# A change to a kernel

A Trainium2 kernel in Tile for eight cores. Each change is traced through the code before it is run; then its result is given, and at the end why.

## The inputs

From the reference program:

~~~python
kernel_name = 'mk_conv_seq_d2_conv_nchw96_r2_13c71b'
~~~

The reference program's inputs, by name, type and shape, before any split over the cores:

~~~text
x: bfloat16 [16, 48, 32, 32]
L0_conv_fc1_w: bfloat16 [48, 48]
L0_conv_fc1_b: bfloat16 [48]
L0_conv_fc1_s: bfloat16 [48]
L0_conv_fc1_t: bfloat16 [48]
L0_conv_ew: bfloat16 [96, 96]
L0_conv_eb: bfloat16 [96]
L0_conv_es: bfloat16 [96]
L0_conv_et: bfloat16 [96]
L0_conv_fc2_w: bfloat16 [48, 96]
L0_conv_fc2_b: bfloat16 [48]
L0_conv_fc2_s: bfloat16 [48]
L0_conv_fc2_t: bfloat16 [48]
L1_conv_w_f: bfloat16 [192, 96, 3, 3]
L1_conv_b_f: bfloat16 [192]
L1_conv_w_b: bfloat16 [192, 96, 3, 3]
L1_conv_b_b: bfloat16 [192]
L1_conv_w_proj: bfloat16 [48, 96]
L1_conv_gamma: bfloat16 [48]
L1_conv_beta: bfloat16 [48]
~~~

## The kernel

This version passes the check below. Parts that the changes do not touch are left out, as marked.

~~~python
import numpy as np
from concourse import mybir
import concourse.bass as bass
F32 = mybir.dt.float32
BF = mybir.dt.bfloat16
U32 = mybir.dt.uint32
U16 = mybir.dt.uint16
AF = mybir.ActivationFunctionType
OP = mybir.AluOpType
AX = mybir.AxisListType
def input_shard_spec():
    return {"x": (("core_a", "core_b", "hbm"), None, None, None)}
def _consts():
    p = np.arange(128)
    eye = np.eye(128, dtype=np.float32)
    off = {}
    cols = []
    n = 0
    def put(name, a):
        nonlocal n
        off[name] = (n, n + a.shape[1])
        cols.append(a.astype(np.float32))
        n += a.shape[1]
# ... lines 24 to 46 left out
def kernel(tc, ins, outs):
# ... lines 48 to 50 left out
    ET = mybir.EngineType
# ... lines 52 to 54 left out
    idd = [nc.dram_tensor("idx_scratch%d" % i, (2, 4096), BF) for i in range(2)]
    ins = {k: v[tuple(slice(None) for _ in v.shape)] for k, v in ins.items()}
    x = ins["x"]
    with tc.tile_pool(name="c", bufs=1) as cp, tc.tile_pool(name="w", bufs=2) as wp, \
            tc.tile_pool(name="za", bufs=2, space=bass.MemoryType.PSUM) as zap, \
            tc.tile_pool(name="zb", bufs=2, space=bass.MemoryType.PSUM) as zbp, \
            tc.tile_pool(name="pw", bufs=1, space=bass.MemoryType.PSUM) as pw_pool, \
            tc.tile_pool(name="ps", bufs=3, space=bass.MemoryType.PSUM) as pp, \
            tc.manual_schedule(engines={ET.PE, ET.Activation, ET.DVE, ET.Pool, ET.SP}):
        def ps(name):
            return pp.tile([128, 512], F32, name=name, tag="w")
        def psa(name):
            return zap.tile([128, 512], F32, name=name, tag="za")
        def psb(name):
            return zbp.tile([128, 512], F32, name=name, tag="zb")
        act.preload_act_table_set("sqrt_and_others")
        x2 = cp.tile([96, 2, 32, 32], BF, name="x2")
# ... lines 72 to 74 left out
        cb = cp.tile([128, cbn.shape[1]], BF, name="cb")
        fw = cp.tile([48, 48], BF, name="fw")
        cf = cp.tile([128, cfn.shape[1]], F32, name="cf")
        prm = {}
        late = []
        def pcol(name, key, rows, n):
            t_ = cp.tile([128, 1], BF, name="prm_" + name)
            prm[name] = t_
            if len(rows) == 2:
                dve.memset(t_[:], 0.0)
            for r0 in rows:
                sp.dma_start(out=t_[r0:r0 + n], in_=ins[key].unsqueeze(1))
        x1 = cp.tile([128, 32, 2, 34], BF, name="x1")
        hs = cp.tile([128, 32, 2, 34], BF, name="hs")
        WX = cp.tile([128, 3, 4, 128], BF, name="WX")
        WH = cp.tile([128, 3, 4, 128], BF, name="WH")
        BT = cp.tile([128, 2, 8, 128], BF, name="BT")
        WcT = cp.tile([98, 3, 128], BF, name="WcT")
        xw = cp.tile([98, 2, 8, 2, 64], BF, name="xw")
        F = cp.tile([96, 2, 128], BF, name="F")
        PJ = cp.tile([128, 2, 128], BF, name="PJ")
        xn = cp.tile([128, 2, 8, 48], F32, name="xn")
        ysb = cp.tile([128, 2, 16, 32], BF, name="ysb")
        xg = cp.tile([128, 2, 16, 32], BF, name="xg")
        dm = cp.tile([128, 512], BF, name="dm")
        wpj = cp.tile([48, 128], BF, name="wpj")
        snd = cp.tile([128, 2], F32, name="snd")
        mh = cp.tile([128, 1], F32, name="mh")
# ... lines 103 to 112 left out
        ewt = cp.tile([96, 96], BF, name="ewt")
# ... lines 114 to 117 left out
        wraw = cp.tile([128, 4 * 864], BF, name="wraw")
# ... lines 119 to 123 left out
        f2w = cp.tile([48, 96], BF, name="f2w")
# ... lines 125 to 136 left out
        pcol("be", "L1_conv_beta", (0, 64), 48)
        def C(name, rows=slice(None)):
            a, b = off[name]
            return cb[rows, a:b]
        def P(name, n=128):
            return prm[name][0:n]
        I = C("I")
        IF = cf[:, 0:128]
        jcol = cf[:, 128:129]
        CMB = cf[:, 129:257]
        warm = pw_pool.tile([128, 512], F32, name="warm")
        def dummy(k=1, n=208):
            for _ in range(k):
                pe.matmul(warm[:, 0:n], lhsT=dm[:, 0:128], rhs=dm[:, 0:n], start=True, stop=True)
        whl = cp.tile([96, 3, 98], BF, name="whl")
        Cc = wp.tile([112, 64], F32, name="Cc")
# ... lines 153 to 155 left out
        dve.memset(mh[:], -0.5)
        pool.memset(xw[96:98].rearrange("p a b c d -> p (a b c d)").bitcast(U32), 0x3F803F80)
        pool.memset(WcT[:, :, 96:128], 0.0)
        pool.memset(BT[:, :, :, 96:128], 0.0)
        pool.memset(F[:].rearrange("p a b -> p (a b)").bitcast(U32), 0)
        pool.memset(x1[32:64].rearrange("p a b c -> p (a b c)").bitcast(U32), 0x3F003F00)
        pool.memset(PJ[:].rearrange("p a b -> p (a b)").bitcast(U32), 0)
        pool.memset(ysb[96:128].rearrange("p a b c -> p (a b c)").bitcast(U32), 0)
        def pads(t_):
            v_ = t_[:].rearrange("p s b w -> p (s b) w")
            pool.memset(v_[0:128, :, 0:34:33], 0.0)
        dummy(k=22)
        x2v = x2[:].rearrange("c b (wr r) (wc k) -> c b wr r wc k", wr=4, wc=4)
        WR = [(0, 3), (1, 2)]
        def xwcopy(hf, w, fn):
            for b in range(2):
                o_ = xw[0:96, hf, 4 * b:4 * b + 4, w, :].rearrange("p q (r k) -> p r q k", r=8)
                fn(o_, x2v[:, b, WR[hf][w]])
        xwcopy(0, 0, dve.tensor_copy)
        xwcopy(0, 1, act.copy)
        xwcopy(1, 0, pool.tensor_copy)
        xwcopy(1, 1, pool.tensor_copy)
        pads(x1)
        pads(hs)
        weffb = cp.tile([48, 49], F32, name="weffb")
        dve.tensor_scalar(weffb[:, 0:48], fw[:], P("fs", 48), None, OP.mult)
        dve.tensor_scalar(weffb[:, 48:49], P("fb", 48), P("fs", 48), P("ft", 48), OP.mult, OP.add)
        whm = cp.tile([48, 98], BF, name="whm")
# ... lines 184 to 189 left out
        W1T = cp.tile([98, 48], BF, name="W1T")
        act.copy(W1T[:], pw[0:98, 0:48])
        def pair_ap(hf, p, k=98):
            return xw[0:k, hf, p].rearrange("p w n -> p (w n)")
        ss = cp.tile([128, 2, 8], F32, name="ss")
        mx = cp.tile([128, 2, 8], F32, name="mx")
        rn = cp.tile([128, 2, 8], F32, name="rn")
        sqv = cp.tile([128, 2, 8], F32, name="sqv")
        nods, sqs, Dqs, xnTs, Gs = [], [], [], [], [[], []]
        for hf in range(2):
# ... lines 200 to 203 left out
            sq = wp.tile([128, 384], F32, name="sq")
# ... lines 205 to 207 left out
        def norms(hf):
            dve.tensor_reduce(ss[:, hf], sqs[hf][:].rearrange("p (q c) -> p q c", q=8), AX.X, OP.add)
            dve.tensor_scalar(mx[:, hf], ss[:, hf], 1e-24, None, OP.max)
            dve.tensor_scalar(sqv[:, hf], ss[:, hf], 1e24, 1.0, OP.mult, OP.min)
            act.activation(mx[:, hf], mx[:, hf], AF.Sqrt)
            Dq = wp.tile([128, 8, 64], BF, name="Dq")
            pool.tensor_tensor(Dq[:], C("I2").unsqueeze(1).to_broadcast([128, 8, 64]),
                               sqv[:, hf].unsqueeze(2).to_broadcast([128, 8, 64]), OP.mult)
            Dqs.append(Dq)
        def normalize(hf):
            dve.reciprocal(rn[:, hf], mx[:, hf])
            for j in range(2):
                q = slice(4 * j, 4 * j + 4)
                dve.tensor_tensor(xn[:, hf, q], nods[hf][:, q], rn[:, hf, q].unsqueeze(2).to_broadcast([128, 4, 48]), OP.mult)
        def transp(hf):
            xnT = [[wp.tile([128, 4, 64], F32, name="xnT%d%d" % (j, w)) for w in range(2)] for j in range(2)]
            for j in range(2):
                pts = [(psa, psb)[j]("pt") for w in range(2)]
                for p in range(4):
                    for w in range(2):
                        r = slice(64 * w, 64 * w + 64)
                        ptv = pts[w][:, 0:256].rearrange("p (q n) -> p q n", q=4)
                        pe.matmul(ptv[64 * w:64 * w + 48, p], lhsT=xn[r, hf, 4 * j + p, :], rhs=IF[r, r], start=True, stop=True)
                for w in range(2):
                    r = slice(64 * w, 64 * w + 48)
                    (act.copy if w == 0 or hf == 1 else dve.tensor_copy)(
                        xnT[j][w][r], pts[w][r, 0:256].rearrange("p (q n) -> p q n", q=4))
            xnTs.append(xnT)
        def gram_pre(hf, j):
            G = (ps, psb)[hf]("G")
            Gv = G[:, 0:256].rearrange("p (q m) -> p q m", q=4)
            pe.matmul(Gv, lhsT=I, rhs=C("NEG").unsqueeze(1).to_broadcast([128, 4, 64]), start=True, stop=False, skip_group_check=True)
            Gs[hf].append(Gv)
        def gram_dq(hf, j):
            pe.matmul(Gs[hf][j], lhsT=C("BO"), rhs=Dqs[hf][:, 4 * j:4 * j + 4], start=False, stop=False, skip_group_check=True)
        def gram(hf, j):
            for p in range(4):
                for w in range(2):
                    a = xnTs[hf][j][w][64 * w:64 * w + 48, p]
                    pe.matmul(Gs[hf][j][64 * w:64 * w + 64, p], lhsT=a, rhs=a, start=False, stop=True, skip_group_check=True)
        esb = cp.tile([96, 1], F32, name="esb")
        pe1 = ps("pe1")
        eT = cp.tile([48, 3, 96], F32, name="eT")
        wc = cp.tile([96, 3, 49], F32, name="wc")
        bA = cp.tile([96, 1], F32, name="bA")
        for j in range(2):
            pe.matmul(pe1[0:48, j * 96:j * 96 + 96], lhsT=ewt[:, 48 * j:48 * j + 48], rhs=I[0:96, 0:96], start=True, stop=True)
        dummy(k=12)
# ... lines 256 to 259 left out
        esf = cp.tile([96, 1], F32, name="esf")
# ... lines 261 to 264 left out
        transp(0)
        pe2 = ps("pe2")
        for j in range(3):
            pe.matmul(pe2[0:96, 49 * j:49 * j + 49], lhsT=eT[:, j], rhs=weffb[:], start=True, stop=True)
        act.activation(wc[:].rearrange("p a b -> p (a b)"), pe2[0:96, 0:147], AF.Identity, scale=esf[:])
        act.preload_act_table_set("gelu_and_others")
# ... lines 271 to 273 left out
        normalize(1)
        dummy(k=3)
        gram(0, 0)
        gram(0, 1)
        pool.tensor_copy(whl[:, :, 0:48], wc[:, :, 0:48])
        pool.tensor_tensor(whl[:, :, 48:96], wc[:, :, 0:48], whl[:, :, 0:48], OP.subtract)
        pool.tensor_tensor(bA[:], wc[:, 2, 48:49], esb[:], OP.add)
        for j in (0, 2):
            pool.tensor_copy(whl[:, j, 96:97], bA[:])
            pool.tensor_tensor(whl[:, j, 97:98], bA[:], whl[:, j, 96:97], OP.subtract)
        ibs, v8s, i8s = [], [], []
        OH1 = cp.tile([128, 8, 512], BF, name="OH1")
        idxB = cp.tile([128, 2, 8, 512], BF, name="idxB")
        Ds = [None, None]
        idxTs = [None, None]
        for hf in range(2):
            v8s.append(cp.tile([128, 8, 8], F32, name="v8_%d" % hf))
            i8s.append(cp.tile([128, 8, 8], U32, name="i8_%d" % hf))
        def topk(hf, p, lag=1):
            if p < 8:
                dve.max(v8s[hf][:, p], Gs[hf][p // 4][:, p % 4])
            if p >= lag:
                dve.max_index(i8s[hf][:, p - lag], v8s[hf][:, p - lag], Gs[hf][(p - lag) // 4][:, (p - lag) % 4])
        def indices(hf):
            ib = wp.tile([128, 64], BF, name="ib")
            dve.tensor_copy(ib[:], i8s[hf][:].rearrange("p a b -> p (a b)"))
            pi = psa("pi")
            for w in range(2):
                r = slice(64 * w, 64 * w + 64)
                pe.matmul(pi[r, 0:64], lhsT=ib[r, :], rhs=I[r, r], start=True, stop=True)
            idxT = wp.tile([128, 64], BF, name="idxT")
            (dve.tensor_copy if hf == 0 else act.copy)(idxT[:], pi[:, 0:64])
            sp.dma_start(out=idd[hf][:, :].rearrange("w (q n) -> (w q) n", n=64), in_=idxT[:])
            idxTs[hf] = idxT
        def idx_bcast(hf, p0, p1):
            for w in range(2):
                srcd = idd[hf][w:w + 1, 512 * p0:512 * p1].to_broadcast([64, 512 * (p1 - p0)])
                sp.dma_start(out=idxB[64 * w:64 * w + 64, hf, p0:p1].rearrange("p a b -> p (a b)"), in_=srcd)
        def make_D(hf):
            D = wp.tile([128, 8, 64], BF, name="D")
            dve.tensor_tensor(D[:], idxTs[hf][:].unsqueeze(1).to_broadcast([128, 8, 64]),
                              C("MK").rearrange("p (a b) -> p a b", a=8), OP.mult)
            Ds[hf] = D
        pf = [None]
        def fc2_weights():
            f2s = cp.tile([48, 96], BF, name="f2s")
            pool.tensor_scalar(f2s[:], f2w[:], P("s2", 48), None, OP.mult)
            pf = psa("pf")
            pe.matmul(pf[0:96, 0:48], lhsT=f2s[:], rhs=I[0:48, 0:48], start=True, stop=True)
            act.copy(F[:, 0, 0:48], pf[0:96, 0:48])
            act.copy(F[:, 1, 64:112], pf[0:96, 0:48])
        be2 = cp.tile([112, 1], F32, name="be2")
        def proj_weights():
            pj = ps("pj")
            pe.matmul(pj[:, 0:48], lhsT=wpj[:], rhs=C("IH")[0:48, 0:48], start=True, stop=True)
            act.copy(PJ[0:48, 0, 0:48], pj[0:48, 0:48])
            act.copy(PJ[64:112, 0, 64:112], pj[64:112, 0:48])
            act.copy(PJ[0:48, 1, 64:112], pj[0:48, 0:48])
            act.copy(PJ[64:112, 1, 0:48], pj[64:112, 0:48])
        pls = {}
        def lstm_mm(i):
            xh, kw = divmod(i, 3)
            pl = psa("pl")
            for g in range(4):
                o0 = g * 864 + xh * 432
                sc = ("IH" if g != 2 else "I") if xh == 0 else ("IQ" if g != 2 else "IH")
                for d in range(2):
                    r = slice(64 * d, 64 * d + 48)
                    src = wraw[r, o0:o0 + 432].rearrange("p (i k) -> p i k", k=9)[:, :, 3 + kw]
                    pe.matmul(pl[r, g * 48:g * 48 + 48], lhsT=src, rhs=C(sc)[r, 64 * d:64 * d + 48], start=True, stop=True)
            pls[i] = pl
        def lstm_ev(i):
            xh, kw = divmod(i, 3)
            Wd = (WX, WH)[xh]
            plv = pls[i][:, 0:192].rearrange("p (g o) -> p g o", g=4)
            act.copy(Wd[0:48, kw, :, 0:48], plv[0:48])
            act.copy(Wd[64:112, kw, :, 64:112], plv[64:112])
        for i in range(3):
            lstm_mm(i)
            lstm_ev(i)
            dummy(k=2)
        for p in range(10):
            topk(0, p, 2)
        pe3 = psb("pe3")
        for j in range(3):
            pe.matmul(pe3[0:98, 96 * j:96 * j + 96], lhsT=whl[:, j], rhs=I[0:96, 0:96], start=True, stop=True)
        act.copy(WcT[:, :, 0:96], pe3[0:98, 0:288].rearrange("p (a b) -> p a b", a=3))
        transp(1)
        def half_ops(hf, modes):
            ops = []
            st = {}
            def add(eng, cost, fn, *a):
                ops.append((eng, cost, fn, a))
            hm = wp.tile([96, 2, 8, 64], BF, name="hm")
            gs = wp.tile([96, 2, 512], BF, name="gs")
            bts = {}
            def bt_mm(q):
                pb = (psa, ps)[hf]("pbt")
                for p in range(4):
                    pe.matmul(pb[:, p * 96:p * 96 + 96], lhsT=pair_ap(hf, 4 * q + p, 96), rhs=WcT[0:96, 1, 0:96], start=True, stop=True)
                bts[q] = pb
            def bt_ev(q):
                act.copy(BT[:, hf, 4 * q:4 * q + 4, 0:96], bts[q][:, 0:384].rearrange("p (a b) -> p a b", a=4))
            def self_mm(w):
                pself = (psb, ps)[hf]("pself")
                pe.matmul(pself[:].rearrange("p (q n) -> p q n", q=8), lhsT=WcT[:, 2], rhs=xw[:, hf, :, w], start=True, stop=True)
                st["self", w] = pself
            def self_ev(w):
                act.activation(gs[:, w], st["self", w][0:96, :], AF.Gelu)
            def oh_mm(p):
                pb = (psa, ps)[hf]("pbc")
                pe.matmul(pb[:], lhsT=C("SEL")[:, 128 * p:128 * p + 128], rhs=Ds[hf][:].rearrange("p a b -> p (a b)"), start=True, stop=True)
                st["pbc", p] = pb
            def oh_ev(p):
                if modes[p] == "P":
                    OH = wp.tile([128, 512], BF, name="OH", bufs=4)
                    dve.tensor_scalar(OH[:], st["pbc", p][:], jcol, None, OP.is_equal)
                elif modes[p] == "S":
                    OH = wp.tile([128, 512], BF, name="OH", bufs=4)
                    dve.tensor_scalar(OH[:], idxB[:, hf, p], jcol, None, OP.is_equal)
                else:
                    OH = OH1[:, p]
                    pool.tensor_scalar(OH, idxB[:, hf, p], jcol, None, OP.is_equal)
                st["OH", p] = OH
            def a_mm(p, w):
                if p < 8:
                    pg = ps("pg")
                    pe.matmul(pg[:].rearrange("p (k n) -> p k n", k=8), lhsT=WcT[:, 0],
                              rhs=xw[:, hf, p, w].unsqueeze(1).to_broadcast([98, 8, 64]),
                              start=True, stop=False, skip_group_check=True)
                    st["pg", p, w] = pg
            def g_mm(p, w):
                if p < 8:
                    r = slice(64 * w, 64 * w + 64)
                    pe.matmul(st["pg", p, w][:], lhsT=BT[r, hf, p], rhs=st["OH", p][r, :], start=False, stop=True, skip_group_check=True)
            def gelu(p, w):
                if p % 2 == 0 and w == 0:
                    st["gl", p // 2] = wp.tile([96, 2, 2, 512], BF, name="gl")
                act.activation(st["gl", p // 2][:, p % 2, w], st["pg", p, w][0:96, :], AF.Gelu)
            def tree(p0, n, lvl):
                gl = st["gl", p0 // 2][:, p0 % 2:p0 % 2 + n].rearrange("p a b n -> p (a b) n")
                if lvl == 0:
                    t1 = st["t1"] = wp.tile([96, 2 * n, 256], BF, name="t1_%d" % n)
                    dve.tensor_tensor(t1[:], gl[:, :, 0:256], gl[:, :, 256:512], OP.max)
                elif lvl == 1:
                    t1 = st["t1"]
                    t2 = st["t2"] = wp.tile([96, 2 * n, 128], BF, name="t2_%d" % n)
                    dve.tensor_tensor(t2[:], t1[:, :, 0:128], t1[:, :, 128:256], OP.max)
                else:
                    hmv = hm[:, :, p0:p0 + n].rearrange("p w a n -> p a w n")
                    if lvl == 2:
                        t3 = st["t2"][:].rearrange("p (a b) n -> p a b n", a=n)
                        dve.tensor_tensor(hmv, t3[:, :, :, 0:64], t3[:, :, :, 64:128], OP.max)
                    else:
                        dve.tensor_tensor(hm[:, :, p0:p0 + n], hm[:, :, p0:p0 + n],
                                          gs[:].rearrange("p w (q n) -> p w q n", q=8)[:, :, p0:p0 + n], OP.max)
            def fc2(sw, b):
                qs = slice(4 * b, 4 * b + 4)
                for k in range(2):
                    w = k ^ sw
                    if b == 0:
                        st["po", sw, k] = (psa if hf == 0 and sw == 0 else ps)("po")
                    o_ = st["po", sw, k][:, 256 * b:256 * b + 256].rearrange("p (q n) -> p q n", q=4)
                    pe.matmul(o_, lhsT=C("R")[0:48, 128 * k:128 * k + 128],
                              rhs=xw[0:48, hf, qs, w], start=(b == 0), stop=False, skip_group_check=True)
                    pe.matmul(o_, lhsT=F[:, k], rhs=hm[:, w, qs], start=False, stop=True, skip_group_check=True)
            def fc2_ev(sw, k, b):
                wr = WR[hf][k ^ sw]
                rows = slice(64 * k, 64 * k + 48)
                src = st["po", sw, k][rows, 256 * b:256 * b + 256].rearrange("p (q r k) -> p r q k", q=4, r=8)
                if k == 0:
                    dst = x1[rows, 8 * wr:8 * wr + 8, b, 1:33]
                    dst = dst.rearrange("p r (q k) -> p r q k", q=4)
                    act.activation(dst, src, AF.Identity, bias=be2[rows])
                else:
                    s0 = 31 - 8 * wr
                    dst = x1[rows, s0 - 7:s0 + 1, b, 1:33][:, ::-1]
                    dst = dst.rearrange("p r (q k) -> p r q k", q=4)
                    dve.tensor_scalar(dst, src, be2[rows], None, OP.add)
            ev_cost = {0: 358, 1: 392}
            for q in range(2):
                add("pe", 0, bt_mm, q)
                add("act", 371, bt_ev, q)
            for w in range(2):
                add("pe", 0, self_mm, w)
                add("act", 478, self_ev, w)
            return locals()
        def run(ops):
            for eng, cost, fn, a in ops:
                fn(*a)
        H0 = half_ops(0, "PPPPSSSS")
        H = H0
        indices(0)
        idx_bcast(0, 4, 8)
        make_D(0)
        dummy(k=3)
        for q in range(2):
            H["bt_mm"](q)
            H["bt_ev"](q)
        H["a_mm"](0, 0)
        H["a_mm"](0, 1)
        for p in (0, 1):
            H["oh_mm"](p)
        for w in range(2):
            H["self_mm"](w)
            H["self_ev"](w)
        H["oh_ev"](0)
        H["oh_ev"](1)
        H["g_mm"](0, 0)
        H["g_mm"](0, 1)
        H["a_mm"](1, 0)
        for p in range(8):
            if p + 2 < 4:
                H["oh_mm"](p + 2)
            H["gelu"](p, 0)
            H["g_mm"](p + 1, 0)
            H["a_mm"](p + 1, 1)
            H["gelu"](p, 1)
            H["g_mm"](p + 1, 1)
            if p + 2 < 8:
                H["oh_ev"](p + 2)
                H["a_mm"](p + 2, 0)
            if p in (2, 4, 6):
# ... lines 497 to 507 left out
            dummy(k=4)
            if p in (1, 3, 5):
                for l in range(4):
                    H["tree"](p - 1, 2, l)
            if p == 3:
                dve.tensor_scalar(be2[:], P("b2", 112), P("s2", 112), P("t2", 112), OP.mult, OP.add)
            if p in (4, 5):
                for k in range(2):
                    topk(1, 2 * (p - 4) + k)
            if p in (6, 7):
                for l in range(4):
                    H["tree"](p, 1, l)
            if p == 6:
                H["fc2"](0, 0)
        for k in range(2):
            H["fc2_ev"](0, k, 0)
        H["fc2"](0, 1)
        for k in range(2):
            H["fc2_ev"](0, k, 1)
        H1 = half_ops(1, "PPPSGSGS")
        q1 = []
        def add1(eng, cost, name, *a):
            q1.append((eng, cost, H1[name], a))
        def pair_idx():
            indices(1)
            idx_bcast(1, 3, 8)
        for p in range(4, 9):
            q1.append(("dve", 266, topk, (1, p)))
            if p in (5, 7):
                add1("pe", 200, "bt_mm", (p - 5) // 2)
                add1("act", 371, "bt_ev", (p - 5) // 2)
        q1.append(("dve", 102, pair_idx, ()))
        add1("pe", 215, "self_mm", 0)
        add1("act", 478, "self_ev", 0)
        q1.append(("dve", 335, make_D, (1,)))
        add1("pe", 215, "self_mm", 1)
        add1("act", 478, "self_ev", 1)
        add1("pe", 215, "oh_mm", 0)
        add1("dve", 658, "oh_ev", 0)
        for p in (4, 6):
            q1.append(("pool", 0, H1["oh_ev"], (p,)))
        for w in range(2):
            add1("pe", 215, "a_mm", 0, w)
        for w in range(2):
            add1("pe", 215, "g_mm", 0, w)
        add1("pe", 215, "oh_mm", 1)
        add1("dve", 658, "oh_ev", 1)
        for p in range(8):
            for w in range(2):
                add1("act", 478, "gelu", p, w)
                add1("pe", 215, "a_mm", p + 1, w)
                add1("pe", 215, "g_mm", p + 1, w)
            if p == 0:
                add1("pe", 215, "oh_mm", 2)
                add1("dve", 658, "oh_ev", 2)
            elif p in (1, 3, 5):
                add1("dve", 263, "oh_ev", p + 2)
            if p % 2 == 0 and p >= 2:
                for l in range(4):
                    add1("dve", (602, 335, 202, 202)[l], "tree", p - 2, 2, l)
            if p == 6:
                add1("pe", 440, "fc2", 0, 0)
        for l in range(4):
            add1("dve", (602, 335, 202, 202)[l], "tree", 6, 2, l)
        for k in range(2):
            add1(("act", "dve")[k], (358, 392)[k], "fc2_ev", 0, k, 0)
        add1("pe", 0, "fc2", 0, 1)
        for k in range(2):
            add1(("act", "dve")[k], (358, 392)[k], "fc2_ev", 0, k, 1)
        n8 = len(q1)
        for hx in (H0,):
            for b in range(2):
                q1.append(("pe", 440, hx["fc2"], (1, b)))
                for k in range(2):
                    q1.append((("act", "dve")[k], (358, 392)[k], hx["fc2_ev"], (1, k, b)))
        add1("pe", 0, "fc2", 1, 0)
        add1("pe", 0, "fc2", 1, 1)
        for b in range(2):
            for k in range(2):
                add1(("act", "dve")[k], (358, 392)[k], "fc2_ev", 1, k, b)
        done = [0]
        def fill(ba, bd, bp=450):
            a = d = e = 0
            while done[0] < len(q1):
                eng, cost, fn, ar = q1[done[0]]
                if eng == "act":
                    if a + cost > ba:
                        return
                    a += cost
                elif eng == "dve":
                    if d + cost > bd:
                        return
                    d += cost
                elif eng == "pe":
                    if e + cost > bp:
                        return
                    e += cost
                fn(*ar)
                done[0] += 1
        st6 = cp.tile([112, 4, 6], F32, name="st6")
        yp = None
        BW = "p (b w) -> p b w"
        GORD = "figo"
        GW = {"i": 0, "f": 1, "g": 2, "o": 3}
        za = {}
        zb = {}
        def xpart(u, part):
            if part == 0:
                za[u] = zap.tile([128, 2, 3, 64], F32, name="za", tag="za")
            elif u % 4 == 0:
                zb[u // 4] = zbp.tile([128, 8, 64], F32, name="zb", tag="zb")
            for gi in ((0, 1), (2, 3))[part]:
                if gi < 3:
                    o_ = za[u][:, :, gi]
                    st_ = gi == 0
                else:
                    o_ = zb[u // 4][:, 2 * (u % 4):2 * (u % 4) + 2]
                    st_ = u % 4 == 0
                for kw in (1, 0, 2):
                    pe.matmul(o_.rearrange("p s (b w) -> p s b w", b=2), lhsT=WX[0:112, kw, GW[GORD[gi]]],
                              rhs=x1[0:112, 2 * u:2 * u + 2, :, kw:kw + 32], start=(kw == 1 and st_), stop=False, skip_group_check=True)
        def proj(t):
            nonlocal yp
            s = t - 16
            if s % 4 == 0:
                yp = ps("yp")
            yv = yp[:, 64 * (s % 4):64 * (s % 4) + 64].rearrange("p (b w) -> p b w", b=2)
            pe.matmul(yv, lhsT=PJ[0:112, 0], rhs=hs[0:112, t, :, 1:33], start=True, stop=False, skip_group_check=True)
            pe.matmul(yv, lhsT=PJ[0:112, 1], rhs=hs[0:112, 31 - t, :, 1:33], start=False, stop=True, skip_group_check=True)
        def yevac(t):
            s = t - 16
            act.copy(ysb[0:112, :, s - 3:s + 1, :].rearrange("p b s w -> p s b w"),
                     yp[0:112, 0:256].rearrange("p (s b w) -> p s b w", s=4, b=2))
            dve.bn_stats(st6[:, s // 4], yp[0:112, 0:256])
        xpart(0, 0)
        xpart(0, 1)
        for t in range(32):
            if t == 8:
                while done[0] < n8:
                    fill(1e9, 1e9, 1e9)
# ... lines 648 to 651 left out
            if t > 0:
                for gi in range(4):
                    for kw in range(3):
                        pe.matmul((z[:, gi] if gi < 3 else zo).rearrange(BW, b=2), lhsT=WH[0:112, kw, GW[GORD[gi]]], rhs=hs[0:112, t - 1, :, kw:kw + 32],
                                  start=False, stop=(kw == 2), skip_group_check=True)
            u = t // 2 + 1
            if u < 16 and u != 4:
                xpart(u, t % 2)
            if t > 16:
                proj(t - 1)
            dummy(k=5 if t >= 8 else 3)
            fig = wp.tile([112, 3, 64], F32, name="fig")
            og = wp.tile([112, 64], F32, name="og")
            act.activation(fig[:], z[0:112], AF.Tanh)
            act.activation(og[:], zo[0:112], AF.Tanh)
            vv = wp.tile([112, 64], F32, name="vv")
            uu = wp.tile([112, 64], F32, name="uu")
            dve.scalar_tensor_tensor(vv[:], fig[:, 0], 1.0, Cc[:], OP.add, OP.mult)
            dve.scalar_tensor_tensor(uu[:], fig[:, 1], 1.0, fig[:, 2], OP.add, OP.mult)
            Cc = wp.tile([112, 64], F32, name="Cc")
            dve.scalar_tensor_tensor(Cc[:], vv[:], 0.5, uu[:], OP.mult, OP.add)
            fill(480, 400)
            th = wp.tile([112, 64], F32, name="th")
            act.activation(th[:], Cc[:], AF.Tanh, scale=0.5)
            dve.scalar_tensor_tensor(hs[0:112, t, :, 1:33], og[:].rearrange(BW, b=2), 1.0, th[:].rearrange(BW, b=2), OP.add, OP.mult)
            fill(760, 700)
            if t > 16 and t % 4 == 0:
                yevac(t - 1)
            if t == 2:
                proj_weights()
            if t == 12:
                pool.memset(xg[32:64].rearrange("p b s w -> p (b s w)").bitcast(U32), 0)
                pool.memset(xg[96:128].rearrange("p b s w -> p (b s w)").bitcast(U32), 0)
                for b in range(2):
                    pool.tensor_copy(xg[0:112, b], x1[0:112, 16:32, b, 1:33])
        proj(31)
        yevac(31)
        mv = cp.tile([112, 2], F32, name="mv")
        dve.bn_aggr(mv[:], st6[:])
        msq = cp.tile([112, 1], F32, name="msq")
        dve.tensor_tensor(msq[:], mv[:, 0:1], mv[:, 0:1], OP.mult)
        dve.tensor_copy(snd[0:112, 0:1], mv[:, 0:1])
        dve.tensor_tensor(snd[0:112, 1:2], mv[:, 1:2], msq[:], OP.add)
        ally = cp.tile([128, 8, 1024], BF, name="ally")
        allx = cp.tile([128, 8, 1024], BF, name="allx")
        alls = cp.tile([128, 8, 2], F32, name="alls")
# ... lines 698 to 704 left out
        ssum = cp.tile([128, 2], F32, name="ssum")
# ... lines 706 to 708 left out
        gst = cp.tile([128, 2], F32, name="gst")
        dve.tensor_copy(gst[:], pst[:, 0:2])
        va = cp.tile([128, 4], F32, name="va")
# ... lines 712 to 715 left out
        sb = cp.tile([128, 2], F32, name="sb")
        dve.tensor_tensor(sb[:, 0:1], va[:, 2:3], P("ga"), OP.mult)
        dve.tensor_tensor(va[:, 3:4], sb[:, 0:1], gst[:, 0:1], OP.mult)
        dve.tensor_tensor(sb[:, 1:2], P("be"), va[:, 3:4], OP.subtract)
        ov = out.rearrange("(r b) c h w -> c r b (h w)", r=8)
        for r in range(8):
            yr = wp.tile([112, 1024], BF, name="yr")
            act.activation(yr[:], ally[0:112, r], AF.Relu, scale=sb[0:112, 0:1], bias=sb[0:112, 1:2])
            fr = wp.tile([112, 2, 16, 32], BF, name="fr")
# ... lines 725 to 732 left out
~~~

## The check

Each version is built for the chip and then run in the instruction-level simulator with its race detector on. The run must end, and the outputs must be finite and agree with the reference within bounds. A version can fail by a data race, a semaphore race, a deadlock, NaN or inf, wrong values, a read of memory that it has not written, or a refusal by the build. The simulator fills memory that was never written with NaN and refuses most reads of bytes that still belong to an earlier tile. Tile gives a tile its slot at its first write; tiles of one tag take their slots in the order in which the code first writes them, while other ready work may be reordered; a deadlock over slots is found when the kernel is built.

## Change 1, to the kernel above

~~~diff
--- before.py
+++ after.py
@@ -88,8 +88,8 @@
         hs = cp.tile([128, 32, 2, 34], BF, name="hs")
         WX = cp.tile([128, 3, 4, 128], BF, name="WX")
         WH = cp.tile([128, 3, 4, 128], BF, name="WH")
-        BT = cp.tile([128, 2, 8, 128], BF, name="BT")
-        WcT = cp.tile([98, 3, 128], BF, name="WcT")
+        BT = cp.tile([128, 2, 8, 96], BF, name="BT")
+        WcT = cp.tile([98, 2, 96], BF, name="WcT")
         xw = cp.tile([98, 2, 8, 2, 64], BF, name="xw")
         F = cp.tile([96, 2, 128], BF, name="F")
         PJ = cp.tile([128, 2, 128], BF, name="PJ")
@@ -155,8 +155,6 @@
         dve.memset(snd[:], 0.0)
         dve.memset(mh[:], -0.5)
         pool.memset(xw[96:98].rearrange("p a b c d -> p (a b c d)").bitcast(U32), 0x3F803F80)
-        pool.memset(WcT[:, :, 96:128], 0.0)
-        pool.memset(BT[:, :, :, 96:128], 0.0)
         pool.memset(F[:].rearrange("p a b -> p (a b)").bitcast(U32), 0)
         pool.memset(x1[32:64].rearrange("p a b c -> p (a b c)").bitcast(U32), 0x3F003F00)
         pool.memset(PJ[:].rearrange("p a b -> p (a b)").bitcast(U32), 0)
@@ -278,7 +276,7 @@
         pool.tensor_copy(whl[:, :, 0:48], wc[:, :, 0:48])
         pool.tensor_tensor(whl[:, :, 48:96], wc[:, :, 0:48], whl[:, :, 0:48], OP.subtract)
         pool.tensor_tensor(bA[:], wc[:, 2, 48:49], esb[:], OP.add)
-        for j in (0, 2):
+        for j in (0,):
             pool.tensor_copy(whl[:, j, 96:97], bA[:])
             pool.tensor_tensor(whl[:, j, 97:98], bA[:], whl[:, j, 96:97], OP.subtract)
         ibs, v8s, i8s = [], [], []
@@ -355,31 +353,25 @@
         for p in range(10):
             topk(0, p, 2)
         pe3 = psb("pe3")
-        for j in range(3):
+        for j in range(2):
             pe.matmul(pe3[0:98, 96 * j:96 * j + 96], lhsT=whl[:, j], rhs=I[0:96, 0:96], start=True, stop=True)
-        act.copy(WcT[:, :, 0:96], pe3[0:98, 0:288].rearrange("p (a b) -> p a b", a=3))
+        act.copy(WcT[:], pe3[0:98, 0:192].rearrange("p (a b) -> p a b", a=2))
         transp(1)
         def half_ops(hf, modes):
             ops = []
             st = {}
             def add(eng, cost, fn, *a):
                 ops.append((eng, cost, fn, a))
-            hm = wp.tile([96, 2, 8, 64], BF, name="hm")
-            gs = wp.tile([96, 2, 512], BF, name="gs")
+            hm = wp.tile([96, 8, 2, 64], BF, name="hm")
+            hmT = wp.tile([128, 8, 96], BF, name="hmT")
             bts = {}
             def bt_mm(q):
                 pb = (psa, ps)[hf]("pbt")
                 for p in range(4):
-                    pe.matmul(pb[:, p * 96:p * 96 + 96], lhsT=pair_ap(hf, 4 * q + p, 96), rhs=WcT[0:96, 1, 0:96], start=True, stop=True)
+                    pe.matmul(pb[:, p * 96:p * 96 + 96], lhsT=pair_ap(hf, 4 * q + p, 96), rhs=WcT[0:96, 1], start=True, stop=True)
                 bts[q] = pb
             def bt_ev(q):
-                act.copy(BT[:, hf, 4 * q:4 * q + 4, 0:96], bts[q][:, 0:384].rearrange("p (a b) -> p a b", a=4))
-            def self_mm(w):
-                pself = (psb, ps)[hf]("pself")
-                pe.matmul(pself[:].rearrange("p (q n) -> p q n", q=8), lhsT=WcT[:, 2], rhs=xw[:, hf, :, w], start=True, stop=True)
-                st["self", w] = pself
-            def self_ev(w):
-                act.activation(gs[:, w], st["self", w][0:96, :], AF.Gelu)
+                act.copy(BT[:, hf, 4 * q:4 * q + 4], bts[q][:, 0:384].rearrange("p (a b) -> p a b", a=4))
             def oh_mm(p):
                 pb = (psa, ps)[hf]("pbc")
                 pe.matmul(pb[:], lhsT=C("SEL")[:, 128 * p:128 * p + 128], rhs=Ds[hf][:].rearrange("p a b -> p (a b)"), start=True, stop=True)
@@ -395,38 +387,47 @@
                     OH = OH1[:, p]
                     pool.tensor_scalar(OH, idxB[:, hf, p], jcol, None, OP.is_equal)
                 st["OH", p] = OH
-            def a_mm(p, w):
-                if p < 8:
-                    pg = ps("pg")
-                    pe.matmul(pg[:].rearrange("p (k n) -> p k n", k=8), lhsT=WcT[:, 0],
-                              rhs=xw[:, hf, p, w].unsqueeze(1).to_broadcast([98, 8, 64]),
-                              start=True, stop=False, skip_group_check=True)
-                    st["pg", p, w] = pg
-            def g_mm(p, w):
-                if p < 8:
-                    r = slice(64 * w, 64 * w + 64)
-                    pe.matmul(st["pg", p, w][:], lhsT=BT[r, hf, p], rhs=st["OH", p][r, :], start=False, stop=True, skip_group_check=True)
-            def gelu(p, w):
-                if p % 2 == 0 and w == 0:
-                    st["gl", p // 2] = wp.tile([96, 2, 2, 512], BF, name="gl")
-                act.activation(st["gl", p // 2][:, p % 2, w], st["pg", p, w][0:96, :], AF.Gelu)
+            def ag_mm(p, h):
+                if p >= 8:
+                    return
+                pg = ps("pg")
+                ns = 5 - h
+                pgv = pg[:, 0:96 * ns].rearrange("p (s o) -> p s o", s=ns)
+                pe.matmul(pgv, lhsT=pair_ap(hf, p), rhs=WcT[:, 0].unsqueeze(1).to_broadcast([98, ns, 96]),
+                          start=True, stop=False, skip_group_check=True)
+                for k in range(ns):
+                    for w in range(2):
+                        r = slice(64 * w, 64 * w + 64)
+                        kk = 4 * h + k
+                        lhs = C("I2")[r] if k == 4 else st["OH", p][r, 64 * kk:64 * kk + 64]
+                        pe.matmul(pgv[r, k], lhsT=lhs, rhs=BT[r, hf, p], start=False, stop=True, skip_group_check=True)
+                st["pg", p, h] = pgv
+            def gelu(p, h):
+                if p % 2 == 0 and h == 0:
+                    st["gl", p // 2] = wp.tile([128, 2, 9, 96], BF, name="gl")
+                act.activation(st["gl", p // 2][:, p % 2, (0, 5)[h]:(5, 9)[h]], st["pg", p, h], AF.Gelu)
             def tree(p0, n, lvl):
-                gl = st["gl", p0 // 2][:, p0 % 2:p0 % 2 + n].rearrange("p a b n -> p (a b) n")
+                gl = st["gl", p0 // 2][:, p0 % 2:p0 % 2 + n]
+                o_ = hmT[:, p0:p0 + n]
                 if lvl == 0:
-                    t1 = st["t1"] = wp.tile([96, 2 * n, 256], BF, name="t1_%d" % n)
-                    dve.tensor_tensor(t1[:], gl[:, :, 0:256], gl[:, :, 256:512], OP.max)
+                    t1 = st["t1"] = wp.tile([128, n, 4, 96], BF, name="t1_%d" % n)
+                    dve.tensor_tensor(t1[:], gl[:, :, 0:4], gl[:, :, 5:9], OP.max)
                 elif lvl == 1:
                     t1 = st["t1"]
-                    t2 = st["t2"] = wp.tile([96, 2 * n, 128], BF, name="t2_%d" % n)
-                    dve.tensor_tensor(t2[:], t1[:, :, 0:128], t1[:, :, 128:256], OP.max)
+                    t2 = st["t2"] = wp.tile([128, n, 2, 96], BF, name="t2_%d" % n)
+                    dve.tensor_tensor(t2[:], t1[:, :, 0:2], t1[:, :, 2:4], OP.max)
+                elif lvl == 2:
+                    t2 = st["t2"]
+                    dve.tensor_tensor(o_, t2[:, :, 0], t2[:, :, 1], OP.max)
                 else:
-                    hmv = hm[:, :, p0:p0 + n].rearrange("p w a n -> p a w n")
-                    if lvl == 2:
-                        t3 = st["t2"][:].rearrange("p (a b) n -> p a b n", a=n)
-                        dve.tensor_tensor(hmv, t3[:, :, :, 0:64], t3[:, :, :, 64:128], OP.max)
-                    else:
-                        dve.tensor_tensor(hm[:, :, p0:p0 + n], hm[:, :, p0:p0 + n],
-                                          gs[:].rearrange("p w (q n) -> p w q n", q=8)[:, :, p0:p0 + n], OP.max)
+                    dve.tensor_tensor(o_, o_, gl[:, :, 4], OP.max)
+            def hm_mm(b, p0=0, p1=4):
+                if p0 == 0:
+                    st["hp", b] = (psb if hf == 0 else ps)("hp")
+                for p in range(p0, p1):
+                    pe.matmul(st["hp", b][0:96, 128 * p:128 * p + 128], lhsT=hmT[:, 4 * b + p], rhs=I, start=(p == 0), stop=True, skip_group_check=True)
+            def hm_ev(b):
+                act.copy(hm[:, 4 * b:4 * b + 4], st["hp", b][0:96].rearrange("p (a w n) -> p a w n", a=4, w=2))
             def fc2(sw, b):
                 qs = slice(4 * b, 4 * b + 4)
                 for k in range(2):
@@ -436,7 +437,7 @@
                     o_ = st["po", sw, k][:, 256 * b:256 * b + 256].rearrange("p (q n) -> p q n", q=4)
                     pe.matmul(o_, lhsT=C("R")[0:48, 128 * k:128 * k + 128],
                               rhs=xw[0:48, hf, qs, w], start=(b == 0), stop=False, skip_group_check=True)
-                    pe.matmul(o_, lhsT=F[:, k], rhs=hm[:, w, qs], start=False, stop=True, skip_group_check=True)
+                    pe.matmul(o_, lhsT=F[:, k], rhs=hm[:, qs, w], start=False, stop=True, skip_group_check=True)
             def fc2_ev(sw, k, b):
                 wr = WR[hf][k ^ sw]
                 rows = slice(64 * k, 64 * k + 48)
@@ -451,12 +452,6 @@
                     dst = dst.rearrange("p r (q k) -> p r q k", q=4)
                     dve.tensor_scalar(dst, src, be2[rows], None, OP.add)
             ev_cost = {0: 358, 1: 392}
-            for q in range(2):
-                add("pe", 0, bt_mm, q)
-                add("act", 371, bt_ev, q)
-            for w in range(2):
-                add("pe", 0, self_mm, w)
-                add("act", 478, self_ev, w)
             return locals()
         def run(ops):
             for eng, cost, fn, a in ops:
@@ -470,29 +465,22 @@
         for q in range(2):
             H["bt_mm"](q)
             H["bt_ev"](q)
-        H["a_mm"](0, 0)
-        H["a_mm"](0, 1)
         for p in (0, 1):
             H["oh_mm"](p)
-        for w in range(2):
-            H["self_mm"](w)
-            H["self_ev"](w)
         H["oh_ev"](0)
         H["oh_ev"](1)
-        H["g_mm"](0, 0)
-        H["g_mm"](0, 1)
-        H["a_mm"](1, 0)
+        H["ag_mm"](0, 0)
+        H["ag_mm"](0, 1)
+        H["ag_mm"](1, 0)
         for p in range(8):
             if p + 2 < 4:
                 H["oh_mm"](p + 2)
             H["gelu"](p, 0)
-            H["g_mm"](p + 1, 0)
-            H["a_mm"](p + 1, 1)
+            H["ag_mm"](p + 1, 1)
             H["gelu"](p, 1)
-            H["g_mm"](p + 1, 1)
             if p + 2 < 8:
                 H["oh_ev"](p + 2)
-                H["a_mm"](p + 2, 0)
+                H["ag_mm"](p + 2, 0)
             if p in (2, 4, 6):
                 lstm_ev(2 + p // 2)
             if p == 0:
@@ -505,105 +493,80 @@
                 lstm_mm(3 + p // 2)
             if p == 4:
                 fc2_weights()
-            dummy(k=4)
+            dummy(k=3)
             if p in (1, 3, 5):
                 for l in range(4):
                     H["tree"](p - 1, 2, l)
             if p == 3:
                 dve.tensor_scalar(be2[:], P("b2", 112), P("s2", 112), P("t2", 112), OP.mult, OP.add)
             if p in (4, 5):
-                for k in range(2):
-                    topk(1, 2 * (p - 4) + k)
-            if p in (6, 7):
+                for k in range(4):
+                    topk(1, 4 * (p - 4) + k)
+            if p == 6:
+                topk(1, 8)
                 for l in range(4):
                     H["tree"](p, 1, l)
-            if p == 6:
-                H["fc2"](0, 0)
+                H["hm_mm"](0)
+                H["hm_ev"](0)
+            if p == 7:
+                for l in range(4):
+                    H["tree"](p, 1, l)
+                H["hm_mm"](1, 0, 3)
+        H["hm_mm"](1, 3, 4)
+        H["hm_ev"](1)
+        H["fc2"](0, 0)
         for k in range(2):
             H["fc2_ev"](0, k, 0)
         H["fc2"](0, 1)
         for k in range(2):
             H["fc2_ev"](0, k, 1)
         H1 = half_ops(1, "PPPSGSGS")
-        q1 = []
-        def add1(eng, cost, name, *a):
-            q1.append((eng, cost, H1[name], a))
+        peq = [[] for _ in range(40)]
+        slB = [[] for _ in range(40)]
+        slA = [[] for _ in range(40)]
+        def H1f(name, *a):
+            return lambda: H1[name](*a)
         def pair_idx():
             indices(1)
             idx_bcast(1, 3, 8)
-        for p in range(4, 9):
-            q1.append(("dve", 266, topk, (1, p)))
-            if p in (5, 7):
-                add1("pe", 200, "bt_mm", (p - 5) // 2)
-                add1("act", 371, "bt_ev", (p - 5) // 2)
-        q1.append(("dve", 102, pair_idx, ()))
-        add1("pe", 215, "self_mm", 0)
-        add1("act", 478, "self_ev", 0)
-        q1.append(("dve", 335, make_D, (1,)))
-        add1("pe", 215, "self_mm", 1)
-        add1("act", 478, "self_ev", 1)
-        add1("pe", 215, "oh_mm", 0)
-        add1("dve", 658, "oh_ev", 0)
-        for p in (4, 6):
-            q1.append(("pool", 0, H1["oh_ev"], (p,)))
-        for w in range(2):
-            add1("pe", 215, "a_mm", 0, w)
-        for w in range(2):
-            add1("pe", 215, "g_mm", 0, w)
-        add1("pe", 215, "oh_mm", 1)
-        add1("dve", 658, "oh_ev", 1)
+            make_D(1)
+        T1 = 1
+        slB[0] += [pair_idx]
+        peq[0] += [H1f("bt_mm", 0)]
+        slA[0] += [H1f("bt_ev", 0)]
+        peq[1] += [H1f("oh_mm", 0), H1f("bt_mm", 1)]
+        slB[1] += [H1f("bt_ev", 1)]
+        slA[1] += [H1f("oh_ev", 0), H1f("oh_ev", 4), H1f("oh_ev", 6)]
+        t0 = 2
         for p in range(8):
-            for w in range(2):
-                add1("act", 478, "gelu", p, w)
-                add1("pe", 215, "a_mm", p + 1, w)
-                add1("pe", 215, "g_mm", p + 1, w)
-            if p == 0:
-                add1("pe", 215, "oh_mm", 2)
-                add1("dve", 658, "oh_ev", 2)
-            elif p in (1, 3, 5):
-                add1("dve", 263, "oh_ev", p + 2)
+            t = t0 + p
+            peq[t] += [H1f("ag_mm", p, 0), H1f("ag_mm", p, 1)]
+            if p < 2:
+                peq[t] += [H1f("oh_mm", p + 1)]
+            slB[t] += [H1f("gelu", p, 0)]
+            slA[t] += [H1f("gelu", p, 1)]
+            if p in (0, 1, 2, 4, 6):
+                slA[t] += [H1f("oh_ev", p + 1)]
             if p % 2 == 0 and p >= 2:
-                for l in range(4):
-                    add1("dve", (602, 335, 202, 202)[l], "tree", p - 2, 2, l)
+                slA[t] += [H1f("tree", p - 2, 2, 0)]
+                slB[t + 1] += [H1f("tree", p - 2, 2, 1)]
+                slA[t + 1] += [H1f("tree", p - 2, 2, 2), H1f("tree", p - 2, 2, 3)]
             if p == 6:
-                add1("pe", 440, "fc2", 0, 0)
-        for l in range(4):
-            add1("dve", (602, 335, 202, 202)[l], "tree", 6, 2, l)
-        for k in range(2):
-            add1(("act", "dve")[k], (358, 392)[k], "fc2_ev", 0, k, 0)
-        add1("pe", 0, "fc2", 0, 1)
-        for k in range(2):
-            add1(("act", "dve")[k], (358, 392)[k], "fc2_ev", 0, k, 1)
-        n8 = len(q1)
-        for hx in (H0,):
-            for b in range(2):
-                q1.append(("pe", 440, hx["fc2"], (1, b)))
-                for k in range(2):
-                    q1.append((("act", "dve")[k], (358, 392)[k], hx["fc2_ev"], (1, k, b)))
-        add1("pe", 0, "fc2", 1, 0)
-        add1("pe", 0, "fc2", 1, 1)
+                peq[t] += [H1f("hm_mm", 0)]
+                slA[t] += [H1f("hm_ev", 0)]
+        t = t0 + 7
+        for f in (lambda: H0["fc2"](1, 0), lambda: H0["fc2"](1, 1)):
+            peq[16] += [f]
         for b in range(2):
             for k in range(2):
-                add1(("act", "dve")[k], (358, 392)[k], "fc2_ev", 1, k, b)
-        done = [0]
-        def fill(ba, bd, bp=450):
-            a = d = e = 0
-            while done[0] < len(q1):
-                eng, cost, fn, ar = q1[done[0]]
-                if eng == "act":
-                    if a + cost > ba:
-                        return
-                    a += cost
-                elif eng == "dve":
-                    if d + cost > bd:
-                        return
-                    d += cost
-                elif eng == "pe":
-                    if e + cost > bp:
-                        return
-                    e += cost
-                fn(*ar)
-                done[0] += 1
+                (slA if b else slB)[16] += [lambda b=b, k=k: H0["fc2_ev"](1, k, b)]
+        endq = [H1f("tree", 6, 2, l) for l in range(4)]
+        endq += [H1f("fc2", 0, 0), H1f("fc2_ev", 0, 0, 0), H1f("fc2_ev", 0, 1, 0), H1f("hm_mm", 1), H1f("hm_ev", 1),
+                 H1f("fc2", 0, 1), H1f("fc2_ev", 0, 0, 1), H1f("fc2_ev", 0, 1, 1)]
+        peq[12] += [H1f("fc2", 1, 0), H1f("fc2", 1, 1)]
+        for b in range(2):
+            for k in range(2):
+                (slA if b else slB)[12] += [H1f("fc2_ev", 1, k, b)]
         st6 = cp.tile([112, 4, 6], F32, name="st6")
         yp = None
         BW = "p (b w) -> p b w"
@@ -643,8 +606,12 @@
         xpart(0, 1)
         for t in range(32):
             if t == 8:
-                while done[0] < n8:
-                    fill(1e9, 1e9, 1e9)
+                for tt in range(8, 11):
+                    for f in peq[tt] + slB[tt] + slA[tt]:
+                        f()
+                    peq[tt], slB[tt], slA[tt] = [], [], []
+                for f in endq:
+                    f()
                 xpart(4, 0)
                 xpart(4, 1)
             z = za[t // 2][:, t % 2]
@@ -659,6 +626,8 @@
                 xpart(u, t % 2)
             if t > 16:
                 proj(t - 1)
+            for f in peq[t]:
+                f()
             dummy(k=5 if t >= 8 else 3)
             fig = wp.tile([112, 3, 64], F32, name="fig")
             og = wp.tile([112, 64], F32, name="og")
@@ -670,16 +639,18 @@
             dve.scalar_tensor_tensor(uu[:], fig[:, 1], 1.0, fig[:, 2], OP.add, OP.mult)
             Cc = wp.tile([112, 64], F32, name="Cc")
             dve.scalar_tensor_tensor(Cc[:], vv[:], 0.5, uu[:], OP.mult, OP.add)
-            fill(480, 400)
+            for f in slB[t]:
+                f()
             th = wp.tile([112, 64], F32, name="th")
             act.activation(th[:], Cc[:], AF.Tanh, scale=0.5)
             dve.scalar_tensor_tensor(hs[0:112, t, :, 1:33], og[:].rearrange(BW, b=2), 1.0, th[:].rearrange(BW, b=2), OP.add, OP.mult)
-            fill(760, 700)
+            for f in slA[t]:
+                f()
             if t > 16 and t % 4 == 0:
                 yevac(t - 1)
             if t == 2:
                 proj_weights()
-            if t == 12:
+            if t == 14:
                 pool.memset(xg[32:64].rearrange("p b s w -> p (b s w)").bitcast(U32), 0)
                 pool.memset(xg[96:128].rearrange("p b s w -> p (b s w)").bitcast(U32), 0)
                 for b in range(2):
~~~

### Trace

1. The diff in order.
 - `BT` narrows to [128,2,8,96] and `WcT` to [98,2,96]; both pad memsets go.
 - The `whl` bias loop covers only j=0; `pe3` takes two blocks (192 columns).
 - `half_ops`: `hm` is re-laid as [96,8,2,64]; `gs`, `self_mm` and `self_ev` go; `hmT` [128,8,96] comes in.
 - `a_mm` and `g_mm` become `ag_mm(p,h)` with pixel rows on partitions, five or four blocks of 96 columns in a `ps` bank; `gl` is [128,2,9,96].
 - `tree` is rewritten; `hm_mm` and `hm_ev` are new, their PSUM from `psb` (half 0) or `ps` (half 1).
 - The half 0 loop is reordered and all of `topk(1, ...)` moves into it.
 - `q1`/`fill` become fixed lists `peq[t]`, `slB[t]`, `slA[t]` and `endq`, so `pair_idx` runs at `slB[0]`.
 - The `xg` work moves from t=12 to t=14.

2. Are the shrunken weights fully written? `act.copy(WcT[:], pe3[0:98, 0:192]...)` fills 98 x 2 x 96. `bt_ev` fills all 96 columns of `BT[:, hf, 4q:4q+4]` for q=0,1. `ag_mm` reads `WcT[:, 0]` and `BT[r, hf, p]`, both wholly inside that. The pads have no reader left. Rows 96:98 of `whl` for j=1 are written in lines that are left out; the `pe3` loop already read them before, and `bt_mm` uses only rows 0:96.

3. Does `ag_mm` fit one bank and accumulate properly? For h=0, ns=5 gives 480 fp32 columns; for h=1, 384. The first matmul covers all 128 partitions and 96*ns columns with start=True. The later ones write `pgv[r, k]`, 64 partitions by 96 columns, with start=False, so each adds where the bits are set. Operands: K=64 on rows r for `C("I2")[r]`, the one-hot slice and `BT[r]`. The contraction rows of lhsT and rhs agree, and the output is on the same r. Block k=4 with I2 adds BT of the pixel itself, which stands in for the old self term. `_consts` is partly left out; I2's use in `Dq` as [128,64] agrees with this shape.

4. Does the max tree cover the nine slots? h=0 fills slots 0:5 (neighbours 0..3 and self at 4), h=1 fills 5:9. Level 0 takes 0:4 against 5:9, level 1 halves 4 to 2, level 2 halves 2 to 1, and level 3 takes slot 4. All nine are used once. Then `hm_mm` multiplies `hmT[:, 4b+p]` [128,96] by I to give [96,128] per p, which is 512 columns for four; `hm_ev` views this as (a w n), matching `hm[:, 4b:4b+4]`. start=True only at p=0 clears the bank's bits, and the other three overwrite clear columns.

5. Could the half 0 `hp` tiles find no `psb` slot? With G(1,0) and G(1,1) in the two zb slots, `topk(1,0..3)` runs at p=4 and `topk(1,4..7)` at p=5, with `max_index` lagging one. The last read of G(1,0) is in `topk(1,4)`, and of G(1,1) in `topk(1,8)` at p=6, ahead of `hm_mm(0)` in the same branch. So hp0 can take G(1,0)'s slot and hp1 G(1,1)'s. `xpart(0,1)` then takes zb[0] after `hm_ev(0)`. No cycle is seen there.

6. `ps`, three slots, half 0: before the loop (0,0), (0,1), (1,0) are live. In p=0, `gelu(0,0)` precedes `ag_mm(1,1)`, and `gelu(0,1)` precedes `ag_mm(2,0)`. Middle trip p=4: (4,1) and (5,0) remain after `gelu(4,0)`, so (5,1) finds a slot. At p=7 both new indices are 8 or more and return. The half 0 order holds.

7. Now the moved `pair_idx`, on the za slots. `zap` has bufs=2, and `psa` draws from tag "za", as does `za[u]` in `xpart`. The writes in order near the LSTM start:
 - `po` for half 0, sw 0: two tiles, evacuated by `fc2_ev(0, k, 1)` before the LSTM loop.
 - `xpart(0, 0)`: `za[0]` [128,2,3,64] F32 takes slot one. It holds z for t=0 and t=1, since `z = za[t // 2][:, t % 2]`.
 - t=0: u = 0//2 + 1 = 1, so `xpart(1, 0)` first writes `za[1]`, slot two.
 - t=0, `slB[0]`: `pair_idx` calls `indices(1)`, where `pi = psa("pi")` is first written by `pe.matmul(pi[r, 0:64], ...)`.

8. Is a slot free for `pi`? `za[0]` is still to be used at t=1: on PE by `pe.matmul((z[:, gi] ...), lhsT=WH..., start=False)` and on ACT by `act.activation(fig[:], z[0:112], AF.Tanh)`. Its release follows both. `za[1]` is used at t=2 and t=3. So `pi`'s matmul must wait for t=1's matmuls on `za[0]`.

9. Can those run first? The scope is `tc.manual_schedule(engines={ET.PE, ...})`, so the PE takes instructions in code order, and `pi`'s matmul stands in front of the t=1 `WH` matmuls. It waits for instructions behind it on its own queue. Nothing on another engine can free `za[0]` earlier, and the Trainium skill's account of the PE queue lets only weight loads move ahead: matmuls keep program order.

10. Why did the earlier form not meet this? At t=0, `fill(480, 400)` ran one `topk` (266; a second makes 532). `fill(760, 700)` ran topk 5, the bt pair and topk 6, then stopped at 798. At t=1, the first fill ran topk 7 with its bt pair, and the second ran topk 8 and `pair_idx`. By then the t=1 `fig` activation was already issued, so `za[0]` was free after its last reader. Moving it to t=0 removes that, while `xpart(1, 0)` still precedes.

11. Remaining places. `endq` holds po0, po1 and hp1 in three `ps` slots, with hp0 evacuated at t=8; that fits. `hmT` adds 1536 bytes a buffer while `gs` frees 2048, and `gl` shrinks from 4096 to 3456. `xg` at t=14 follows the `fc2_ev` work of list 12, which writes x1 rows 16..31; list 16's writes go to rows 0..7 (k=0: wr=1 gives 8..15) or mirrored ones, and a value fault there would be met only after the build.

12. Weighing: the slot wait in steps 7 to 9 is certain on every schedule, because the PE order is fixed and both za slots stay live. It is a cycle over slots, met when the kernel is built, before any value is computed. The forecast is a deadlock, with `indices(1)` at t=0 waiting for `za[0]`.

Verdict before the run: it deadlocks (chance of passing: 4 in 100).

### Result

The version deadlocked.

~~~text
concourse.bass_interp.DeadlockException: Deadlock detected!
Tile pi_924 (needed by I-925, InstMatmult from kernel.py::301) is waiting for a slot of tag 'za' of pool 'za' (bufs=2); all of that tag's slots are held by za_883, za_897.
If the tiles on a line above must be live at the same time, raise bufs= for their tag or give some of them another tag.
Core 0, ins I-926, InstMatmult from kernel.py::301 deadlocked waiting for instruction I-925, InstMatmult from kernel.py::301 to start in instruction I-926
Core 0, ins I-928, InstTensorCopy from kernel.py::303 deadlocked waiting for instruction I-925, InstMatmult from kernel.py::301 to complete in instruction I-928
Core 0, ins I-928, InstTensorCopy from kernel.py::303 deadlocked waiting for instruction I-926, InstMatmult from kernel.py::301 to complete in instruction I-928
Core 0, ins I-929, InstDMACopy from kernel.py::304 deadlocked waiting for instruction I-928, InstTensorCopy from kernel.py::303 to complete in instruction I-929
Core 0, ins I-930, InstDMACopy from kernel.py::309 deadlocked waiting for instruction I-929, InstDMACopy from kernel.py::304 to complete in instruction I-930
Core 0, ins I-931, InstDMACopy from kernel.py::309 deadlocked waiting for instruction I-929, InstDMACopy from kernel.py::304 to complete in instruction I-931
Core 0, ins I-931, InstDMACopy from kernel.py::309 deadlocked waiting for instruction I-930, InstDMACopy from kernel.py::309 to start in instruction I-931
Core 0, ins I-933, InstTensorTensor from kernel.py::312 deadlocked waiting for instruction I-928, InstTensorCopy from kernel.py::303 to complete in instruction I-933
Core 0, ins I-935, InstActivation from kernel.py::645 deadlocked waiting for instruction I-928, InstTensorCopy from kernel.py::303 to start in instruction I-935
Core 0, ins I-936, InstTensorScalarPtr from kernel.py::646 deadlocked waiting for instruction I-935, InstActivatio
~~~

## Trying a fix

Steps 7 to 9 found it: pi_924 needs a 'za' slot (bufs=2) while za_883 and za_897, za[0] and za[1], stay live, so I-925 blocks PE. Half 1's pi needs another tag. Also, t == 14 precedes list 16's writes to x1 rows 24:32.

~~~diff
--- before.py
+++ after.py
@@ -296,5 +296,5 @@
             ib = wp.tile([128, 64], BF, name="ib")
             dve.tensor_copy(ib[:], i8s[hf][:].rearrange("p a b -> p (a b)"))
-            pi = psa("pi")
+            pi = (psa, ps)[hf]("pi")
             for w in range(2):
                 r = slice(64 * w, 64 * w + 64)
@@ -651,5 +651,5 @@
             if t == 2:
                 proj_weights()
-            if t == 14:
+            if t == 16:
                 pool.memset(xg[32:64].rearrange("p b s w -> p (b s w)").bitcast(U32), 0)
                 pool.memset(xg[96:128].rearrange("p b s w -> p (b s w)").bitcast(U32), 0)
~~~

At t=0 the three ps slots hold only pbt and pi, both drained before t=1 asks for two. Later peaks are three, each drained by earlier ACT or DVE work. Step 11 placed list 16's rows wrongly: wr=3 and wr=0 both give rows 24:32, so the xg copy now follows both halves of fc2_ev. Remaining risk: gram(1, 1) in left-out lines must likely precede the moved topk at p=5. Chance of passing: 85 in 100.

The patched version passed the check.

The pass confirms the two edits together; neither was run alone, so the `xg` fault is shown by the code, not by a run. The patch cures both faults and keeps the early `pair_idx`; nothing was run on a chip. It places the `xg` work two steps later than change 1 did, and half 1's `pi` now draws on the `ps` slots. The forecast's "must likely precede" is a guess at left-out lines.

## Why change 1 failed

A tile waits for a free slot of its tag, and if every holder of that tag still has a use queued behind that wait on the same engine, none of them ever frees its slot. The first half is the message's rule; the fixed order comes from `tc.manual_schedule`. Before the change, the `fill` budgets brought `pair_idx` to t=1, after `fig` had been issued.

The second fault's rule: a copy must come after, in the code, the writes it is meant to read. `WR[0]` = (0, 3) puts half 0's sw=1 writes into `x1` rows 24 to 31 for both k, at t=16, while `xg` takes rows 16:32. The order the tool keeps follows the code, so a copy placed at t=14 is not held for writes that the code makes later.

On a chip. The build stops while the instructions are being ordered, so no program exists and nothing reaches a chip.

The trace in hindsight. Steps 7 to 9 decided it, and the message confirms the cause. Step 10's budgets recount correctly.

Step 11 is false about `xg`; its slot and byte counts hold. "list 12, which writes x1 rows 16..31": with `WR[1]` = (1, 2) it writes 16..23 for k=0 and k=1. "list 16's writes go to rows 0..7": with `WR[0]` = (0, 3), k=0 gives wr=3 and k=1 gives s0=31, so both write 24..31. The copy into `xg` at t=14 would thus have read `x1[0:112, 16:32]` before list 16 filled 24..31: a second fault, masked by the deadlock and not run on its own. The patched version lacks it, since its copy stands at the end of t=16, after all four list 16 evacuations.

Step 6, "both new indices are 8 or more and return": only `ag_mm(8, 1)` is called at p=7. Step 5's two G tiles rest on left-out lines. Step 2's "Rows 96:98 of `whl`" are its columns 96:98: `whl` is [96, 3, 98], and they become rows 96:98 only in `pe3`.

To carry over. When deferred work moves to a fixed earlier step of a manually ordered loop, list the live tiles of each tag it draws from. Check that some holder can be freed without anything that stands behind the new first write on its engine, directly or through waits on other engines. Recompute which rows each moved write fills before any copy that reads them.
